# A change to a kernel

A Trainium2 kernel in raw Bass for eight cores. Each change is traced through the code before it is run; then its result is given, and at the end why.

## The kernel

This version passes the check below. Parts that the changes do not touch are left out, as marked.

~~~python
import math
import numpy as np
import ml_dtypes
import concourse.bass as bass
import concourse.mybir as mybir
from concourse.bass_utils import run_bass_kernel_spmd
F32 = mybir.dt.float32
BF16 = mybir.dt.bfloat16
I8 = mybir.dt.int8
AF = mybir.ActivationFunctionType
ALU = mybir.AluOpType
AX = mybir.AxisListType
S = 2048
D = 1024
NT = 16
NCH = 8
H = 16
DHR = 32
DLAT = 256
DFF = 4096
VW = H * 65
EPS_LN = 1e-5
EPS_RMS = 1e-8
EXP_SCALE = float(1.0 / math.sqrt(96.0))
CL_LO = float(np.float32(np.exp(np.float64(-160.0) / math.sqrt(96.0))))
BF = ml_dtypes.bfloat16
WIDTH = {F32: 4, BF16: 2, I8: 1}
def _rope_tables():
    j = np.arange(16, dtype=np.float64)
    inv = 10000.0 ** (-j / 16.0)
    ang = inv[:, None] * np.arange(S, dtype=np.float64)[None, :]
    cos, sin = np.cos(ang), np.sin(ang)
    return (np.ascontiguousarray(np.concatenate([cos, cos] * 4, 0).astype(BF)),
            np.ascontiguousarray(np.concatenate([-sin, sin] * 4, 0).astype(BF)))
def _swapped(perm):
    return perm.reshape(-1, 2, 16)[:, ::-1, :].reshape(-1)
def _qr_perm():
    perm = []
    for h in range(H):
        perm += [h * 32 + 2 * k for k in range(16)]
        perm += [h * 32 + 2 * k + 1 for k in range(16)]
    return np.array(perm)
def _kr_perm():
    return np.array([2 * k for k in range(16)] + [2 * k + 1 for k in range(16)])
def _mask_tri():
    k = np.arange(128)[:, None]
    q = np.arange(128)[None, :]
    return np.ascontiguousarray(np.tile((q >= k).astype(BF), (1, 2)))
class Region:
    def __init__(self, nc, at, end):
        self.nc, self.at, self.end = nc, at, end
    def take(self, name, parts, cols, dt):
        t = self.nc.alloc_sbuf_tensor_at(name, [parts, cols], dt, offset=self.at)
        self.at += -(-cols * WIDTH[dt] // 32) * 32
        assert self.at <= self.end, (name, self.at, self.end)
        return t
class Kern:
    pass
SEMS = ("c_set c_ld w0_ld a_lnx v_xq t_tp v_tp t_pre v_pre v_kr w_at v_p t_pv v_r v_nm "
# ... lines 60 to 62 left out
        "wl3 wl4 wl5 ws0 ws1 ws2 ws3 ws4 ws5 g_k g_p g_n g_r g_r2 g_l1 a_o v_o v_bn v_ag v_add v_bx "
        "v_mx a_n v_r2 v_acc a_sq x0 x1 x2 x3 x4 x5 x6 x7 xr0 xr1 xr2 xr3 c2_ld d_kr d_h d_op v_qr "
        "v_cl v_i a_i t_i a_pre v_bn0 v_mx0 g_l0 g_n0 v_rt w0_kr w_av "
        "v_ps v_pa g_pp g_pn a_pn v_xa v_xs v_xg g_q g_ln a_tp v_ob g_ob v_al g_lt a_t1 a_lv v_nr v_qb ").split()
def allocate(nc, k):
    base = 16512
    top = nc.sbuf_usable_end
    R = Region(nc, base, top)
# ... lines 71 to 74 left out
    k.ones_b = R.take("c_ones_b", 128, 128, BF16)
    k.ones_cf = R.take("c_ones_cf", 128, 1, F32)
    k.small = {}
    k.nb80 = R.take("nb80", 128, 1, F32)
# ... lines 79 to 100 left out
    R = Region(nc, whole, free)
# ... lines 102 to 113 left out
    R = Region(nc, mid, free)
# ... lines 115 to 118 left out
    R = Region(nc, free, top)
# ... lines 120 to 131 left out
    R = Region(nc, mid, mid2)
    k.xin = [R.take(f"xin{i}", 128, D, F32) for i in range(8)]
    R = Region(nc, mid2 + 49152, top)
# ... lines 135 to 138 left out
    k.bn0 = R.take("bn0", 128, 12 * NT, F32)
    R = Region(nc, mid2, top)
    k.w_ob = R.take("w_ob", 128, 8 * D, BF16)
    for b in range(2):
        R = Region(nc, free, top)
        f = k.ffn[b]
        if b == 0:
            f.xT = [R.take(f"xT{b}{p}", 128, 8 * 1024, BF16) for p in range(2)]
        else:
            f.xT = [R.take(f"xT{b}0", 128, 8 * 1024, BF16)]
            k.acc = R.take("sqacc", 128, 1024, F32)
            k.sqd = [R.take("sqd0", 128, 1024, F32)]
            f.wb = [R.take(f"wb{b}{i}", 128, 1024, BF16) for i in range(4)]
        mid = R.at
        f.hbuf = R.take(f"hbuf{b}", 128, 32 * 1024, BF16)
        f.raw = [R.take(f"wraw{b}{i}", 128, 1024, F32) for i in range(NRAW)]
        if b == 0:
            f.wqi = [R.take(f"wqi{b}{i}", 128, 1024, I8) for i in range(2)]
            f.wb = [R.take(f"wb{b}{i}", 128, 1024, BF16) for i in range(NW)]
            f.B16 = R.take("B16", 128, 32, F32)
            k.B2R = R.take("B2R", 128, D, BF16)
            k.row0 = R.take("row0", 128, 128, BF16)
            k.hscr = [R.take(f"hscr{i}", 128, 1024, I8) for i in range(2)]
            k.b1r = R.take("b1r", 32, 128, F32)
            k.b1i = R.take("b1i", 32, 128, I8)
            k.b1f = R.take("b1f", 32, 128, F32)
            k.b2r = R.take("b2r", 1, D, F32)
            k.b2i = R.take("b2i", 1, D, I8)
        else:
            f.xT.append(R.take(f"xT{b}1", 128, 8 * 1024, BF16))
            k.sqd.append(R.take("sqd1", 128, 1024, F32))
            f.wb += [R.take(f"wb{b}{i}", 128, 1024, BF16) for i in (4, 5)]
            f.wqi = [R.take(f"wqi{b}{i}", 128, 1024, I8) for i in range(2)]
        R = Region(nc, mid + 24 * 2048, top)
# ... lines 173 to 175 left out
    R = Region(nc, free, top)
    lo = R.at
    lnT_a = R.take("lnT1a", 128, NCH * 1024, BF16)
    k.pbuf1 = [R.take(f"pbuf1{i}", 128, 1024, BF16) for i in range(NP1)]
# ... lines 180 to 208 left out
    R = Region(nc, mid, mid2)
    k.vwT = [R.take(f"vwT{i}", 128, 8 * 512, BF16) for i in range(2)]
    R = Region(nc, mid4, top)
    k.tp_ln["ln1"] = [R.take(f"tp_ln1{i}", 128, D, BF16) for i in range(2)]
    R = Region(nc, mid2, mid3)
    k.owT = R.take("owT", 128, 8 * D, BF16)
    R = Region(nc, lo, lo + 16384)
    k.obr = R.take("ob_raw", 65, D, F32)
    k.obh = R.take("ob_part", 65, D, BF16)
    R = Region(nc, mid3, mid4)
    k.oR = R.take("ob_rows", 65, D, BF16)
    k.psA = nc.alloc_psum_tensor("psA", [128, 2048], F32)
    k.psB = nc.alloc_psum_tensor("psB", [128, 2048], F32)
LN_BASE = {"ln0": 0, "lnq": 16, "ln1": 32, "lnd": 48}
TP_BASE = {"ln0": 0, "ln1": 16}
def pe_transpose(e, k, tag, t):
    b = LN_BASE[tag]
    pt = k.tp_ps[t % 2]
    e.wait_ge(k.s["a_lnx"], b + t + 1)
    if t >= 2:
        e.wait_ge(k.s["v_tp"], TP_BASE[tag] + t - 1)
    for c in range(NCH):
        m = e.transpose(pt[:, c * 128:(c + 1) * 128],
                        k.tp_ln[tag][t % 2][:, c * 128:(c + 1) * 128], k.identB[:])
    m.then_inc(k.s["t_tp"], 1)
def dve_tp_evac(e, k, tag, fmT, t, per=NT):
    b = LN_BASE[tag]
    e.wait_ge(k.s["t_tp"], b + t + 1)
    e.tensor_copy(fmT[:].rearrange("p (c k) -> p c k", k=per * 128)[:, :, (t % per) * 128:(t % per + 1) * 128],
                  k.tp_ps[t % 2].rearrange("p (c k) -> p c k", k=128)).then_inc(k.s["v_tp"], 1)
NEXT_AT = {2: 0, 3: 1, 5: 2, 6: 3, 8: 4, 9: 5, 11: 6, 12: 7}
def po_pair(k, i):
    return ff_pair(k, i + 1)
# ... lines 242 to 274 left out
def post_transpose(e, k, b, t):
    tag = FF[b]["tag"]
    pt = k.tp_ps[t % 2]
    e.wait_ge(k.s["a_lnx"], LN_BASE[tag] + t + 1)
    if t >= 2:
        e.wait_ge(k.s["a_tp"], 16 * b + t - 1)
    for c in range(NCH):
        m = e.transpose(pt[:, c * 128:(c + 1) * 128],
                        k.tp_ln[tag][t % 2][:, c * 128:(c + 1) * 128], k.identB[:])
    m.then_inc(k.s["t_tp"], 1)
def post_statistics(e, k, b, i):
    f, n = k.ffn[b], 16 * b + i
    bn = k.pbn[i % 2]
    if n >= 2:
        e.wait_ge(k.s["v_pa"], n - 1)
    for h in range(2):
        e.wait_ge(k.s["t_o"], 2 * n + h + 1)
        e.bn_stats(bn[:, h * 6:h * 6 + 6], po_pair(k, i)[:, h * 512:(h + 1) * 512]).then_inc(k.s["v_ps"], 1)
    e.wait_ge(k.s["v_ps"], 2 * n + 2)
    e.bn_aggr(f.pmv[:, 2 * i:2 * i + 2], bn[:]).then_inc(k.s["v_pa"], 1)
def post_residual(e, k, b, i):
    f, x = k.ffn[b], k.xs[:, i * D:(i + 1) * D]
    if b == 0 and i % 4 == 0:
        e.wait_ge(k.s[f"xr{i // 4}"], 64)
    e.wait_ge(k.s["a_pn"], 16 * b + i + 1)
    e.tensor_tensor(x, x, f.o[i % 2][:], ALU.add).then_inc(k.s["v_xa"], 1)
def post_next(e, k, b, i):
    f, n = k.ffn[b], 16 * b + i
    bn = k.xbn[i % 2]
    if n >= 2:
        e.wait_ge(k.s["v_xg"], n - 1)
    e.wait_ge(k.s["v_xa"], n + 1)
    for h in range(2):
        e.bn_stats(bn[:, h * 6:h * 6 + 6], k.xs[:, i * D + h * 512:i * D + (h + 1) * 512]).then_inc(k.s["v_xs"], 1)
    e.wait_ge(k.s["v_xs"], 2 * n + 2)
    e.bn_aggr(f.lmv[:, 2 * i:2 * i + 2], bn[:]).then_inc(k.s["v_xg"], 1)
def post_quantise(e, k, t):
    f = k.ffn[0]
    e.wait_ge(k.s["g_ln"], t + 1)
    if t >= 2:
        e.wait_ge(k.s["a_lnx"], LN_BASE["lnq"] + t - 1)
    e.tensor_scalar(f.xq[t % 2][:], k.xs[:, t * D:(t + 1) * D], f.lmv[:, 2 * t:2 * t + 1],
                    f.lsc[:, t:t + 1], ALU.subtract, ALU.mult).then_inc(k.s["v_xq"], 1)
# ... lines 318 to 344 left out
def post_normalise(e, k, b, i):
    f, n = k.ffn[b], 16 * b + i
    e.wait_ge(k.s["g_pn"], n + 1)
    if n >= 2:
        e.wait_ge(k.s["v_xa"], n - 1)
    e.activation(f.o[i % 2][:], po_pair(k, i), AF.Identity, bias=f.pnm[:, i:i + 1],
                 scale=f.prs[:, i:i + 1]).then_inc(k.s["a_pn"], 1)
def post_rows(e, k, b, t):
    f, tag = k.ffn[b], FF[b]["tag"]
    if t >= 2:
        e.wait_ge(k.s["t_tp"], LN_BASE[tag] + t - 1)
    row = k.tp_ln[tag][t % 2]
    if b == 0:
        e.wait_ge(k.s["v_xq"], t + 1)
        e.activation(row[:], f.xq[t % 2][:], AF.Identity, scale=1.0 / 16.0).then_inc(k.s["a_lnx"], 1)
    else:
        e.wait_ge(k.s["g_ln"], 16 + t + 1)
        e.activation(row[:], k.xs[:, t * D:(t + 1) * D], AF.Identity, bias=f.lnm[:, t:t + 1],
                     scale=f.lsc[:, t:t + 1]).then_inc(k.s["a_lnx"], 1)
def post_turned(e, k, b, t):
    f = k.ffn[b]
    e.wait_ge(k.s["t_tp"], LN_BASE[FF[b]["tag"]] + t + 1)
    e.activation(f.xT[t // 8][:].rearrange("p (c k) -> p c k", k=1024)[:, :, (t % 8) * 128:(t % 8 + 1) * 128],
                 k.tp_ps[t % 2].rearrange("p (c k) -> p c k", k=128), AF.Identity).then_inc(k.s["a_tp"], 1)
# ... lines 369 to 383 left out
def post_roots(e, k, b, i):
    f, n, c = k.ffn[b], 16 * b + i, slice(i, i + 1)
    e.wait_ge(k.s["v_pa"], n + 1)
    e.tensor_scalar(f.pvv[:, c], f.pmv[:, 2 * i + 1:2 * i + 2], EPS_LN, None, ALU.add).then_inc(k.s["g_pp"], 1)
    e.wait_ge(k.s["g_pp"], 2 * n + 1)
    e.tensor_tensor(f.prs[:, c], f.pvv[:, c], k.nhalf[:, 0:1], ALU.pow).then_inc(k.s["g_pp"], 1)
    e.wait_ge(k.s["g_pp"], 2 * n + 2)
    e.tensor_scalar(f.pnm[:, c], f.pmv[:, 2 * i:2 * i + 1], f.prs[:, c], -1.0, ALU.mult,
                    ALU.mult).then_inc(k.s["g_pn"], 1)
# ... lines 393 to 414 left out
def post_gpsimd(e, k, b):
    for i in range(NT):
        post_roots(e, k, b, i)
        if i in NEXT_AT:
            post_scales(e, k, b, NEXT_AT[i])
NP0 = 6
LAG0 = 3
FILL_AT = (2, 7, 12, 17, 22, 27)
def l0_plan():
    items, counts = [], {"a_i": 0, "v_i": 0}
    steps = 0
    def add(kind, sem, **what):
        it = Kern()
        it.kind, it.n, it.slot = kind, len(items), len(items) % 2
        counts[sem] += 1
        it.done = (sem, counts[sem])
        it.f = what
        items.append(it)
        return it
# ... lines 434 to 464 left out
def l0_made(k, kind, j):
    return max(it.done[1] for it in k.l0 if it.kind == kind and it.f["j"] == j)
def l0_steps(k):
    return [it for it in k.l0 if it.kind == "e"]
# ... lines 469 to 534 left out
def l0_pre_bank(k, x):
    return k.psA[:, x * 512:(x + 1) * 512] if x < 4 else k.psB[:, (x - 2) * 512:(x - 1) * 512]
def l0_tensor(e, k):
    e.wait_ge(k.s["c_ld"], 32)
    for nq in range(4):
# ... lines 540 to 542 left out
        for x in range(6):
# ... lines 544 to 550 left out
            for c in range(8):
                mm = e.matmul(l0_pre_bank(k, x), wt[:, c * step + lo:c * step + lo + 128],
                              k.lnT0[:, c * S + nq * 512:c * S + (nq + 1) * 512],
                              start=(c == 0), stop=(c == 7))
            mm.then_inc(k.s["t_pre"], 1)
    items = k.l0
    steps = l0_steps(k)
    def slot_free(it):
        if it.n >= 2:
            sem, val = items[it.n - 2].done
            e.wait_ge(k.s[sem], val)
        elif it.n == 0:
            e.wait_ge(k.s["a_pre"], 8)
            e.wait_ge(k.s["w_at"], 64)
            e.wait_ge(k.s["v_pre"], 16)
    def project(it):
# ... lines 567 to 570 left out
        for g in range(2):
            out = k.psA[:, base + g * 512:base + (g + 1) * 512]
            for lk in range(2):
# ... lines 574 to 585 left out
                mm = e.matmul(out, a, b, start=(lk == 0), stop=(lk == 1))
        mm.then_inc(k.s["t_i"], 1)
    def scores(it):
        slot_free(it)
        j, qb, kc = it.f["j"], it.f["qb"], it.f["kc"]
        if qb == 0 and kc == 0:
            e.wait_ge(k.s["d_op"], 48 * (j + 1))
            e.wait_ge(k.s["d_kr"], 32)
        for hh, (q, kk) in enumerate(((k.qA, k.kA), (k.qB, k.kB))):
            lo = it.slot * 1024 + hh * 512
            mm = e.matmul(k.psA[:, lo + it.off:lo + 512], kk[j % 2][0:96, kc * 128:(kc + 1) * 128],
                          q[j % 2][0:96, qb * 512 + it.off:(qb + 1) * 512], start=True, stop=True)
        mm.then_inc(k.s["t_i"], 1)
    def product(it):
        j, kc = it.f["j"], it.f["kc"]
# ... lines 601 to 616 left out
        for hh in range(2):
            mm = e.matmul(sm[hh * 64:(hh + 1) * 64, it.off:512], k.ones64[:],
                          p[:, hh * 512 + it.off:(hh + 1) * 512], start=it.first, stop=it.last)
        mm.then_inc(k.s["t_pv"], 1)
    for it in items:
        if it.kind != "e":
# ... lines 623 to 629 left out
def l0_vector(e, k):
    e.memset(k.eps[:], EPS_LN).then_inc(k.s["c_set"], 1)
    e.memset(k.ones_f[:], 1.0).then_inc(k.s["c_set"], 1)
    e.memset(k.ones_b[:], 1.0).then_inc(k.s["c_set"], 1)
    e.memset(k.ones_cf[:], 1.0).then_inc(k.s["c_set"], 1)
    e.memset(k.nb80[:], float(-80.0 / math.sqrt(96.0))).then_inc(k.s["c_set"], 1)
    def statistics(t):
        e.wait_ge(k.s[f"x{t % 8}"], 16 * (t // 8 + 1))
        for h in range(2):
            e.bn_stats(k.bn0[:, t * 12 + h * 6:t * 12 + h * 6 + 6],
                       k.xin[t % 8][:, h * 512:(h + 1) * 512]).then_inc(k.s["v_bn0"], 1)
        e.wait_ge(k.s["v_bn0"], 2 * t + 2)
        e.bn_aggr(k.mv0[:, 2 * t:2 * t + 2], k.bn0[:, t * 12:t * 12 + 12]).then_inc(k.s["v_mx0"], 1)
# ... lines 643 to 691 left out
    def it_done(it):
        return k.s[it.done[0]], it.done[1]
    def clamp(it):
        p = k.pbuf[it.e % NP0][:].rearrange("p (h c) -> p h c", c=512)
        e.wait_ge(*it_done(it))
        c = e.tensor_scalar(p[:, :, it.off:512], p[:, :, it.off:512], 1.0, CL_LO, ALU.min, ALU.max)
        if it.f["kc"] < 4 * it.f["qb"]:
            c.then_inc(k.s["v_p"], 1)
            return
        c.then_inc(k.s["v_cl"], 1)
        e.wait_ge(k.s["v_cl"], it.block * 4 + it.f["kc"] - 4 * it.f["qb"] + 1)
        d = p[:, :, it.off:it.off + 128]
        e.tensor_tensor(d, d, k.mask2[:].rearrange("p (h c) -> p h c", c=128), ALU.mult).then_inc(k.s["v_p"], 1)
    def norm(it, part):
        g = it.block
        pv, sm = k.psB[:, (g % 2) * 1024:][:, 0:512], k.psB[:, (g % 2) * 1024 + 512:][:, 0:512]
        rd = k.rden0[g % 2]
        if part < 4:
            e.wait_ge(k.s["t_pv"], it.e + 1)
            c = slice(part * 128, (part + 1) * 128)
            e.reciprocal(rd[:, c], sm[:, c]).then_inc(k.s["v_r"], 1)
            return
        e.wait_ge(k.s["v_r"], 4 * g + 4)
        c0 = it.f["j"] * S + it.f["qb"] * 512
        e.tensor_tensor(k.attn[:, c0:c0 + 512], pv, rd[:], ALU.mult).then_inc(k.s["v_nm"], 1)
    for it in items:
        if it.kind != "e":
            fill(it)
            continue
        clamp(it)
        if todo:
            norm(*todo.pop(0))
        if len(todo) > 3:
            norm(*todo.pop(0))
        if it.e >= LAG0 and steps[it.e - LAG0].last:
            todo += [(steps[it.e - LAG0], part) for part in range(5)]
    todo += [(steps[-1], part) for part in range(5)]
    for x in todo:
        norm(*x)
def l0_scalar(e, k):
    rstd, nmr = k.small["ln0_rstd"], k.small["ln0_nmr"]
    def before(nq):
        for x in range(2):
            e.wait_ge(k.s["t_pre"], 6 * nq + x + 1)
            e.activation(k.c_qb[:, x * S + nq * 512:x * S + (nq + 1) * 512], l0_pre_bank(k, x),
                         AF.Identity).then_inc(k.s["a_pre"], 1)
# ... lines 738 to 749 left out
    for it in k.l0:
        f, slot = it.f, k.psA[:, it.slot * 1024:(it.slot + 1) * 1024]
        if it.kind == "v" and f["kc"] % 2 == 0:
            e.wait_ge(k.s["t_i"], it.n + 1)
            e.activation(k.v0[:, f["kc"] * D:(f["kc"] + 1) * D], slot, AF.Identity).then_inc(k.s["a_i"], 1)
        elif it.kind == "q":
            e.wait_ge(k.s["t_i"], it.n + 1)
            if f["j"] >= 2:
                e.wait_ge(k.s["t_i"], [s for s in steps if s.f["j"] == f["j"] - 2][-1].n + 1)
            e.activation(k.qA[f["j"] % 2][:, f["half"] * 1024:(f["half"] + 1) * 1024], slot,
                         AF.Identity).then_inc(k.s["a_i"], 1)
        elif it.kind == "e":
            e.wait_ge(k.s["t_i"], it.n + 1)
            if it.e >= NP0:
                e.wait_ge(k.s["t_pv"], it.e - NP0 + 1)
            e.activation(k.pbuf[it.e % NP0][:].rearrange("p (h c) -> p h c", c=512)[:, :, it.off:512],
                         slot.rearrange("p (h c) -> p h c", c=512)[:, :, it.off:512], AF.Exp,
                         scale=EXP_SCALE, bias=k.nb80[:]).then_inc(k.s["a_i"], 1)
FF = (dict(tag="lnq", src1="w1t", src2="w2t"), dict(tag="lnd", src1="wupt", src2="wdnt"))
NW, NRAW, AHEAD = 6, 4, 4
TILES = (4, 5, 6, 7, 0, 1, 2, 3)
ADD_AT = (2, 3, 5, 6, 8, 9, 11, 12)
def ff_used(b, p, i):
    if i < 32:
        return "t_up", (b * 2 + p) * 32 + (i // 2) * 2 + 2
    oh, hp = divmod(i - 32, 16)
    return "t_dn", ((b * 2 + p) * 2 + oh) * 23 + (hp + 1 if hp < 15 else 23)
def ff_slot_loads(b, v):
    first = [64 + (s - 64) % NW for s in range(NW)]
    per = [len(range(f, 128, NW)) for f in first]
    s = v % NW
    return 16 * (b * per[s] + (v - first[s]) // NW + 1)
def ff_slot_stores(b, i):
    s = i % NW
    return 16 * (b * len(range(s, 64, NW)) + i // NW + 1)
def ff_source(k, b, i):
    if i < 32:
        hg, kh = divmod(i, 2)
        return k.h[FF[b]["src1"]][kh * 512:(kh + 1) * 512, hg * 256:(hg + 1) * 256].rearrange(
            "(k p) m -> p k m", p=128)
    oh, hp = divmod(i - 32, 16)
    return k.h[FF[b]["src2"]][hp * 256:(hp + 1) * 256, oh * 512:(oh + 1) * 512].rearrange(
        "(k p) m -> p k m", p=128)
def ff_raw(e, k, b, i):
    e.dma_start(out=k.ffn[b].raw[i % NRAW][:].rearrange("p (k m) -> p k m", m=256 if i < 32 else 512),
                in_=ff_source(k, b, i)).then_inc(k.s[f"wr{i % NRAW}"], 16)
def ff_sync(e, k, b):
    f = k.ffn[b]
    if b == 0:
        e.wait_ge(k.s["t_i"], l0_steps(k)[-1].n + 1)
    for i in range(4 if b else 0, 64):
        if i >= NRAW:
            e.wait_ge(k.s["v_q1"], b * 64 + i - NRAW + 1)
        ff_raw(e, k, b, i)
        if i == NRAW - 1:
            e.wait_ge(k.s["v_nm"], 32)
            e.dma_start(out=k.b1r[:], in_=k.h["b1"].rearrange("(c p) -> c p", p=128)).then_inc(k.s["b_ld"], 16)
            e.dma_start(out=k.b2r[:], in_=k.h["b2"].rearrange("(o d) -> o d", o=1)).then_inc(k.s["b_ld"], 16)
    for i in range(64):
        v = 64 + i
        sem, n = ff_used(b, (v - NW) // 64, (v - NW) % 64)
        e.wait_ge(k.s[sem], n)
        if v - NW < 64:
            e.wait_ge(k.s[f"ws{(v - NW) % NW}"], ff_slot_stores(b, v - NW))
        e.wait_ge(k.s[f"ws{i % NW}"], ff_slot_stores(b, i))
        e.dma_start(out=f.wb[v % NW][:], in_=f.wq[i]).then_inc(k.s[f"wl{v % NW}"], 16)
def ff_gpsimd(e, k, b):
    f = k.ffn[b]
    for i in range(64):
        e.wait_ge(k.s["q2"], b * 64 + i + 1)
        e.dma_start(out=f.wq[i], in_=f.wb[i % NW][:]).then_inc(k.s[f"ws{i % NW}"], 16)
        if i % 2 and 7 <= i < 23:
            post_scales(e, k, b, 8 + (i - 7) // 2)
    if b == 0:
        e.wait_ge(k.s["v_q1"], 64)
        for h in range(2):
            e.dma_start(out=k.vwT[h][:].rearrange("p (k m) -> p k m", m=512),
                        in_=k.h["vwt"][:, h * 512:(h + 1) * 512].rearrange("(k p) m -> p k m", p=128)
                        ).then_inc(k.s["w_v"], 16)
    for p in range(2):
        if b == 1:
            ff_rms_root(e, k, p)
        for x in range(10 if b == 0 and p else 8):
            if x < 8:
                ff_root(e, k, b, p, x)
            if b == 0 and p and x >= 2:
                l1_root(e, k, 8 + x - 2)
        if b == 0 and p == 0:
            for n in range(8):
                l1_root(e, k, n)
def ff_root(e, k, b, p, x):
    g, tt = k.s["g_p"], TILES[x]
    n = (b * 2 + p) * 8 + x
    e.wait_ge(k.s["v_ag"], n + 1)
# ... lines 844 to 861 left out
def ff_posts(b, p, x):
    return (p * 8 + x) * 2 if b == 0 else 32 + (p * 8 + x) * 3
def ff_rms_root(e, k, p):
    g = k.s["g_r"]
    e.wait_ge(k.s["v_r2"], p + 1)
    if p:
        e.wait_ge(k.s["g_n"], 24)
# ... lines 869 to 878 left out
    e.wait_ge(k.s["g_r2"], p + 1)
def ff_bank(k, tt):
    return k.psA[:, tt * 512:(tt + 1) * 512] if tt < 4 else k.psB[:, (tt - 4) * 512:(tt - 3) * 512]
def ff_pair(k, u):
    return (k.psA[:, 0:1024], k.psA[:, 1024:2048], k.psB[:, 1024:2048])[u % 3]
def ff_taken(k, b, p, oh, tt):
    x = TILES.index(tt)
    return k.s["a_o" if x % 2 == 0 else "v_o"], ((b * 2 + p) * 2 + oh) * 4 + x // 2 + 1
def ff_wait_unit(e, k, b, p, i):
    if p == 0:
        e.wait_ge(k.s["q2"], b * 64 + i + 1)
    else:
        v = 64 + i
        e.wait_ge(k.s[f"wl{v % NW}"], ff_slot_loads(b, v))
def ff_tensor(e, k, b):
    f = k.ffn[b]
# ... lines 895 to 897 left out
    for p in range(2):
        if p:
            e.wait_ge(k.s["a_tp"], 16 * b + NT)
        for hg in range(16):
            for kh in range(2):
                ff_wait_unit(e, k, b, p, 2 * hg + kh)
            for hx in range(2):
                hc = 2 * hg + hx
                u = p * 32 + hc
                if hc >= 3:
                    e.wait_ge(k.s[evac], b * 64 + u - 2)
                elif p:
                    for tt in ((0, 1), (2, 3), (6, 7))[hc]:
                        e.wait_ge(*ff_taken(k, b, 0, 1, tt))
                else:
                    e.wait_ge(k.s["a_pn"], 16 * b + (15, 16, 14)[hc])
                for th in range(2):
                    for c in range(8):
                        mm = e.matmul(ff_pair(k, hc)[:, th * 512:(th + 1) * 512],
                                      f.wb[(p * 64 + 2 * hg + c // 4) % NW][
                                          :, (c % 4) * 256 + hx * 128:(c % 4) * 256 + hx * 128 + 128],
                                      f.xT[p][:, c * 1024 + th * 512:c * 1024 + (th + 1) * 512],
                                      start=(c == 0), stop=(c == 7))
                mm.then_inc(k.s["t_up"], 1)
            if p == 0 and 3 <= hg < 11:
                if b == 0 and hg == 3:
                    e.wait_ge(k.s["v_b"], 7)
                post_transpose(e, k, b, 5 + hg)
            if b == 0 and p and 7 <= hg < 15:
                l1_transpose(e, k, hg - 7)
        for oh in range(2):
            ff_down(e, k, b, f, p, oh)
def ff_down(e, k, b, f, p, oh):
    evac = "v_up" if b == 0 else "a_up"
    def free(tt):
        if oh:
            e.wait_ge(*ff_taken(k, b, p, 0, tt))
        elif tt in (4, 5):
            if p:
                e.wait_ge(*ff_taken(k, b, p - 1, 1, tt))
                if b == 0:
                    e.wait_ge(k.s["a_t1"], 8)
            else:
                e.wait_ge(k.s["a_tp"], 16 * b + NT)
        else:
            e.wait_ge(k.s[evac], b * 64 + p * 32 + {3: 30, 0: 31, 1: 32}[tt // 2])
    def tile(hc, tt):
        w = f.wb[(p * 64 + 32 + oh * 16 + hc // 2) % NW]
        if hc == 0:
            free(tt)
            if b == 0:
                e.matmul(ff_bank(k, tt), k.row0[:], k.B2R[:, oh * 512:(oh + 1) * 512], start=True, stop=False)
        return e.matmul(ff_bank(k, tt), f.hbuf[:, hc * 1024 + tt * 128:hc * 1024 + (tt + 1) * 128],
                        w[:, (hc % 2) * 512:(hc % 2 + 1) * 512], start=(hc == 0 and b == 1), stop=(hc == 31))
    for hp in range(16):
        ff_wait_unit(e, k, b, p, 32 + oh * 16 + hp)
        late = b == 1 and oh == 1 and hp == 0
        for hx in range(2):
            hc = 2 * hp + hx
            if oh == 0:
                e.wait_ge(k.s["a_up"], b * 64 + p * 32 + hc + 1)
            for tt in TILES:
                if late and tt == TILES[7]:
                    continue
                mm = tile(hc, tt)
                if hc == 31:
                    mm.then_inc(k.s["t_dn"], 1)
        if late:
            tt = TILES[7]
            free(tt)
            e.wait_ge(k.s["v_acc"], p * 32 + 32)
            for x in range(8):
                mm = e.matmul(ff_bank(k, tt)[:, x:x + 1], k.acc[:, x * 128:(x + 1) * 128], k.ones_cf[:],
                              start=True, stop=True)
            mm.then_inc(k.s["t_rm"], 1)
            e.wait_ge(k.s["v_r2"], p + 1)
            for hc in range(2):
                mm = tile(hc, tt)
        if hp < 15:
            mm.then_inc(k.s["t_dn"], 1)
def ff_quant1(e, k, b, f, i):
    e.wait_ge(k.s[f"wr{i % NRAW}"], 16 * (b * 16 + i // NRAW + 1))
    if i >= 2:
        e.wait_ge(k.s["q2"], b * 64 + i - 1)
    scale = 64.0 if b == 0 else k.ainv[:, 0:1] if i < 32 else k.ainv[:, 1:2]
    e.tensor_scalar(f.wqi[i % 2][:], f.raw[i % NRAW][:], scale, None, ALU.mult).then_inc(k.s["v_q1"], 1)
def ff_weight(e, k, b, i):
    ff_quant1(e, k, b, k.ffn[b], i)
    if b == 1:
        ff_quant2_dve(e, k, b, k.ffn[b], i)
def ff_quant2_free(e, k, b, i):
    e.wait_ge(k.s["v_q1"], b * 64 + i + 1)
    if i >= NW:
        sem, n = ff_used(b, 0, i - NW)
        e.wait_ge(k.s[sem], n)
        e.wait_ge(k.s[f"ws{i % NW}"], ff_slot_stores(b, i - NW))
def ff_quant2_act(e, k, b, f, i):
    ff_quant2_free(e, k, b, i)
    e.activation(f.wb[i % NW][:], f.wqi[i % 2][:], AF.Identity, scale=1.0 / 64.0).then_inc(k.s["q2"], 1)
def ff_quant2_dve(e, k, b, f, i):
    ff_quant2_free(e, k, b, i)
    e.tensor_scalar(f.wb[i % NW][:], f.wqi[i % 2][:], 1.0, -1.0, ALU.min, ALU.max).then_inc(k.s["q2"], 1)
def ff_half(f, p, oh, tt):
    mem = f.xT[p][:] if oh == 0 else f.hbuf[:, 23 * 1024:31 * 1024]
    return mem.bitcast(F32)[:, tt * 512:(tt + 1) * 512]
def ff_copy_out(e, k, b, f, p, oh, mine):
    for x, tt in enumerate(TILES):
        if x % 2 != mine:
            continue
        e.wait_ge(k.s["t_dn"], ((b * 2 + p) * 2 + oh) * 23 + 16 + x)
        if mine == 0:
            e.activation(ff_half(f, p, oh, tt), ff_bank(k, tt), AF.Identity).then_inc(k.s["a_o"], 1)
        else:
            e.tensor_copy(ff_half(f, p, oh, tt), ff_bank(k, tt)).then_inc(k.s["v_o"], 1)
def ff_half_stats(e, k, b, f, p, oh, x):
    tt = TILES[x]
    e.wait_ge(*ff_taken(k, b, p, oh, tt))
    e.bn_stats(k.bn[:, tt * 12 + oh * 6:tt * 12 + oh * 6 + 6], ff_half(f, p, oh, tt)).then_inc(k.s["v_bn"], 1)
    if oh:
        n = (b * 2 + p) * 16 + 9 + x
        e.wait_ge(k.s["v_bn"], n)
        if p or b:
            e.wait_ge(k.s["g_n"], (b * 2 + p) * 8)
        e.bn_aggr(k.mv[:, 2 * tt:2 * tt + 2], k.bn[:, tt * 12:tt * 12 + 12]).then_inc(k.s["v_ag"], 1)
def ff_add(e, k, b, f, p, x):
    tt = TILES[x]
    t = p * 8 + tt
    e.wait_ge(k.s["a_n"], (b * 2 + p) * 8 + x + 1)
    for oh in range(2):
        xs = k.xs[:, t * D + oh * 512:t * D + (oh + 1) * 512]
        e.tensor_tensor(xs, xs, ff_half(f, p, oh, tt), ALU.add).then_inc(k.s["v_add"], 1)
    if b == 0:
        n = p * 8 + x
        for oh in range(2):
            e.wait_ge(k.s["v_add"], 2 * n + 1 + oh)
            e.bn_stats(k.bnx[:, oh * 6:oh * 6 + 6], k.xs[:, t * D + oh * 512:t * D + (oh + 1) * 512]
                       ).then_inc(k.s["v_bx"], 1)
        e.wait_ge(k.s["v_bx"], 2 * n + 2)
        e.bn_aggr(k.mvx[:, 2 * t:2 * t + 2], k.bnx[:]).then_inc(k.s["v_mx"], 1)
        e.wait_ge(k.s["v_mx"], n + 1)
def ff_normalise(e, k, b, f, p, x):
    tt = TILES[x]
    e.wait_ge(k.s["g_n"], (b * 2 + p) * 8 + x + 1)
    for oh in range(2):
        o = ff_half(f, p, oh, tt)
        if oh == 0:
            e.wait_ge(*ff_taken(k, b, p, 0, tt))
        m = e.activation(o, o, AF.Identity, bias=k.nm[:, tt:tt + 1], scale=k.rs[:, tt:tt + 1])
    m.then_inc(k.s["a_n"], 1)
def ff_vector(e, k, b):
    f = k.ffn[b]
    for p in range(2):
        for hc in range(32):
# ... lines 1051 to 1065 left out
            else:
                e.wait_ge(k.s["a_sq"], u + 1)
                if hc == 0:
                    if p:
                        e.wait_ge(k.s["t_rm"], 1)
                    e.tensor_copy(k.acc[:], k.sqd[0][:]).then_inc(k.s["v_acc"], 1)
                else:
                    e.wait_ge(k.s["v_acc"], u)
                    e.tensor_tensor(k.acc[:], k.acc[:], k.sqd[u % 2][:], ALU.add).then_inc(k.s["v_acc"], 1)
            if p and hc in ADD_AT:
                ff_add(e, k, b, f, 0, ADD_AT.index(hc))
        for oh in range(2):
            for hp in range(16):
                i = 32 + oh * 16 + hp + AHEAD
                if p == 0 and i < 64:
                    ff_weight(e, k, b, i)
                if oh and hp < 8:
                    ff_half_stats(e, k, b, f, p, 0, hp)
                if b == 1 and oh and hp == 0:
                    e.wait_ge(k.s["t_rm"], p + 1)
                    if p:
                        e.wait_ge(k.s["g_r"], 1)
                    e.tensor_copy(k.ss[:], ff_bank(k, TILES[7])[:, 0:8]).then_inc(k.s["v_r2"], 1)
            ff_copy_out(e, k, b, f, p, oh, 1)
        for x in range(8 + 2 * p):
            if x < 8:
                ff_half_stats(e, k, b, f, p, 1, x)
            if p and x >= 2:
                ff_add(e, k, b, f, 1, x - 2)
def ff_scalar(e, k, b):
    f = k.ffn[b]
    for p in range(2):
        for hc in range(32):
            hg = hc // 2
            u = p * 32 + hc
            if p == 0 and hc % 2 == 0:
                if b == 0:
                    ff_quant2_act(e, k, b, f, hc + AHEAD)
                    ff_quant2_act(e, k, b, f, hc + AHEAD + 1)
# ... lines 1105 to 1108 left out
            if p and hc == 0:
                e.wait_ge(k.s["t_dn"], (b * 2 + 1) * 2 * 23)
            if p and hc == 23:
                e.wait_ge(k.s["v_add"], b * 32 + 16)
            h = f.hbuf[:, hc * 1024:(hc + 1) * 1024]
            if b == 0:
                e.wait_ge(k.s["v_up"], u + 1)
                e.activation(h, k.hscr[u % 2][:], AF.Relu, scale=1.0 / 16.0).then_inc(k.s["a_up"], 1)
            else:
                e.wait_ge(k.s["t_up"], 64 + u + 1)
                e.activation(h, ff_pair(k, hc), AF.Gelu).then_inc(k.s["a_up"], 1)
                e.wait_ge(k.s["a_up"], 64 + u + 1)
                if u >= 2:
                    e.wait_ge(k.s["v_acc"], u - 1)
                e.activation(k.sqd[u % 2][:], h, AF.Square).then_inc(k.s["a_sq"], 1)
            if p and 1 <= hc < 9:
                ff_normalise(e, k, b, f, 0, hc - 1)
            if b == 0 and p and 14 <= hc < 30 and hc % 2 == 0:
                l1_row(e, k, (hc - 14) // 2)
            if b == 0 and p and 17 <= hc and hc % 2:
                l1_turned(e, k, (hc - 17) // 2)
        for oh in range(2):
            for hp in range(16):
                i = 32 + oh * 16 + hp + AHEAD
                if b == 0 and p == 0 and i < 64:
                    ff_quant2_act(e, k, b, f, i)
            ff_copy_out(e, k, b, f, p, oh, 0)
    if b == 1:
        for x in range(8):
            ff_normalise(e, k, b, f, 1, x)
NP1 = 4
LAG1 = 2
ORDER = (0, 1, 2, 3, 4, 8, 9, 5, 10, 11, 6, 12, 7, 13, 14, 15)
PLACE = {u: x for x, u in enumerate(ORDER)}
LATE = {13: 55, 14: 57, 15: 58}
def l1_fill():
    parts = []
    for u in ORDER:
        parts += [(u, c) for c in range(8)] if u < 8 else [(u, None)]
    at = [[] for _ in range(64)]
    for i in range(64):
        n = {2: 3, 3: 0, 6: 2, 9: 2, 13: 2 if i < 48 else 1}.get(i % 16, 1)
        for _ in range(n):
            if parts and (parts[0][0] < 13 or i >= LATE[parts[0][0]]):
                at[i].append(parts.pop(0))
    assert not parts
    return at
def l1_squares():
    at, made = [[] for _ in range(64)], {}
    for i, x in enumerate(l1_fill()):
        for u, c in x:
            made[u] = i
    for x in range(8):
        i = max(made[8 + x] - 5, made[x] + 1, made[6 + x] + 1 if x >= 2 else 0)
        assert i < made[8 + x]
        at[i].append(x)
    return at
def l1_pv_at():
    at = [[] for _ in range(64 + LAG1 + 1)]
    for i in range(64):
        at[i + LAG1 + (1 if i % 16 == 0 else 0)].append(i)
    return at
def l1_tile(n):
    return n // 8 * 8 + TILES[n % 8]
def l1_root(e, k, n):
    t = l1_tile(n)
    g, vv, rstd, nmr = k.s["g_lt"], k.small["ln1_vv"], k.small["ln1_rstd"], k.small["ln1_nmr"]
    c = slice(t, t + 1)
    e.wait_ge(k.s["v_mx"], n + 1)
    e.tensor_scalar(vv[:, c], k.mvx[:, 2 * t + 1:2 * t + 2], EPS_LN, None, ALU.add).then_inc(g, 1)
    e.wait_ge(g, 2 * n + 1)
    e.tensor_tensor(rstd[:, c], vv[:, c], k.nhalf[:, 0:1], ALU.pow).then_inc(g, 1)
    e.wait_ge(g, 2 * n + 2)
    e.tensor_scalar(nmr[:, c], k.mvx[:, 2 * t:2 * t + 1], rstd[:, c], -1.0, ALU.mult,
                    ALU.mult).then_inc(k.s["g_l1"], 1)
def l1_row(e, k, n):
    t = l1_tile(n)
    e.wait_ge(k.s["g_l1"], n + 1)
    if n >= 2:
        e.wait_ge(k.s["t_tp"], LN_BASE["ln1"] + n - 1)
    e.activation(k.tp_ln["ln1"][n % 2][:], k.xs[:, t * D:(t + 1) * D], AF.Identity,
                 bias=k.small["ln1_nmr"][:, t:t + 1], scale=k.small["ln1_rstd"][:, t:t + 1]
                 ).then_inc(k.s["a_lnx"], 1)
def l1_transpose(e, k, n):
    pt = k.tp_ps[n % 2]
    e.wait_ge(k.s["a_lnx"], LN_BASE["ln1"] + n + 1)
    if n in (0, 1, 8, 9):
        e.wait_ge(*ff_taken(k, 0, n // 8, 1, 4 + n % 2))
    if 2 <= n < 10:
        e.wait_ge(k.s["a_t1"], n - 1)
    elif n >= 10:
        e.wait_ge(k.s["v_tp"], TP_BASE["ln1"] + n - 9)
    for c in range(NCH):
        m = e.transpose(pt[:, c * 128:(c + 1) * 128],
                        k.tp_ln["ln1"][n % 2][:, c * 128:(c + 1) * 128], k.identB[:])
    m.then_inc(k.s["t_tp"], 1)
def l1_columns(k, n):
    t = l1_tile(n)
    return k.lnT1[t // 8][:].rearrange("p (c k) -> p c k", k=1024)[:, :, (t % 8) * 128:(t % 8 + 1) * 128]
def l1_turned(e, k, n):
    e.wait_ge(k.s["t_tp"], LN_BASE["ln1"] + n + 1)
    if n == 0:
        e.wait_ge(k.s["v_add"], 16)
    e.activation(l1_columns(k, n), k.tp_ps[n % 2].rearrange("p (c k) -> p c k", k=128),
                 AF.Identity).then_inc(k.s["a_t1"], 1)
V_GROUPS = ([(h, n) for h in range(2) for n in range(8)] + [(h, n) for h in range(2) for n in range(8, 16)])
def l1_value_place(kc):
    return kc if kc < 7 else 15 if kc == 7 else kc - 1
def l1_value(k, kc, lo, n):
    at = l1_value_place(kc) * D + lo
    return k.v1[:, at:at + n]
def l1_sync(e, k):
    for dst, src in ((k.qb8, "qb"), (k.kbp, "kb"), (k.vb8, "vb")):
        e.dma_start(out=dst[:], in_=k.h[src].rearrange("(c p) -> p c", p=128),
                    allow_slow_non_contiguous=True).then_inc(k.s["l1b_ld"], 16)
    e.wait_ge(k.s["t_tp"], LN_BASE["ln1"] + NT)
    for i in range(128):
# ... lines 1226 to 1242 left out
def l1_gpsimd(e, k):
    e.wait_ge(k.s["t_dn"], 92)
    e.memset(k.half[:], 0.5).then_inc(k.s["g_one"], 1)
    e.wait_ge(k.s["g_one"], 1)
# ... lines 1247 to 1267 left out
def l1_unit(k, j, u):
    lo = 1024 + (PLACE[u] % 2) * 512
    return k.psB[:, lo:lo + 512]
def l1_tensor(e, k):
    def values(g):
        h, n = V_GROUPS[g]
        kc = l1_tile(n)
        if g < 4:
            e.wait_ge(*ff_taken(k, 0, 1, 1, g))
        else:
            e.wait_ge(k.s["a_lv"], g - 3)
        if n >= 8 and h == 0:
            e.wait_ge(k.s["v_tp"], TP_BASE["ln1"] + n - 7)
        for dc in range(NCH):
            mm = e.matmul(k.psA[:, (g % 4) * 512:(g % 4 + 1) * 512],
                          k.lnT1[kc // 8][:, dc * 1024 + (kc % 8) * 128:dc * 1024 + (kc % 8 + 1) * 128],
                          k.vwT[h][:, dc * 512:(dc + 1) * 512], start=(dc == 0), stop=(dc == 7))
        mm.then_inc(k.s["t_lv"], 1)
    def bank_free(j, u):
        n = 16 * j + PLACE[u]
        if n >= 2:
            e.wait_ge(k.s["v_f"], n - 1)
    def project(j, u, dc):
# ... lines 1291 to 1300 left out
        if dc == 7:
            mm.then_inc(k.s["t_f"], 1)
    def bound(j, u):
        bank_free(j, u)
        e.wait_ge(k.s["v_sq"], 8 * j + u - 7)
        for hh in range(2):
            mm = e.matmul(l1_unit(k, j, u)[hh * 64:(hh + 1) * 64, :], k.ones_b[:, 0:64], k.sq1[u % 2][:],
                          start=True, stop=True)
        mm.then_inc(k.s["t_f"], 1)
    e.wait_ge(k.s["w_v"], 32)
    for g in range(16):
# ... lines 1312 to 1317 left out
    for x, u in enumerate(ORDER):
        if u >= 8:
            bound(0, u)
        else:
            if x == 0:
                e.wait_ge(*ff_taken(k, 0, 1, 1, 6))
                e.wait_ge(*ff_taken(k, 0, 1, 1, 7))
            for dc in range(NCH):
                project(0, u, dc)
# ... lines 1327 to 1332 left out
    def scores(j, i):
# ... lines 1334 to 1339 left out
        for hh in range(2):
            r = hh * 64
            mm = e.matmul(k.psA[:, (n % 2) * 1024 + hh * 512: (n % 2) * 1024 + (hh + 1) * 512],
                          kp[r:r + 64, kc * 128:(kc + 1) * 128], qp[r:r + 64, b * 512:(b + 1) * 512],
                          start=True, stop=True)
        mm.then_inc(k.s["t_s"], 1)
    def product(j, i):
        n, b, kc = 64 * j + i, i // 16, i % 16
# ... lines 1348 to 1355 left out
        for hh in range(2):
            mm = e.matmul(k.psB[hh * 64:(hh + 1) * 64, 512:1024], k.ones64[:],
                          p[:, hh * 512:(hh + 1) * 512], start=(kc == 0), stop=(kc == 15))
        mm.then_inc(k.s["t_pv1"], 1)
    for j in range(8):
        for i in range(64):
# ... lines 1362 to 1373 left out
            if j == 7 and i == 40:
                e.wait_ge(k.s["v_ab"], 128)
                e.matmul(k.psB[0:1, 1024:1152], k.ones_cf[:], k.alA[:], start=True,
                         stop=True).then_inc(k.s["t_af"], 1)
            if j == 7 and i == 46:
                e.wait_ge(k.s["v_al"], 4)
                e.matmul(k.psB[:, 1536:1538], k.ones_f[0:1, :], k.atot[:, 2:4], start=True,
                         stop=True).then_inc(k.s["t_af"], 1)
    for i in range(LAG1 + 1):
        for x in pv_at[64 + i]:
            product(7, x)
def l1_vector(e, k):
# ... lines 1386 to 1392 left out
    def project(j, u):
        q, nq = u < 4, u % 4
        dst = (k.qp if q else k.kp)[j % 2]
        if u == 0 and j >= 2:
            e.wait_ge(k.s["t_s"], 64 * (j - 1))
        e.wait_ge(k.s["t_f"], 16 * j + PLACE[u] + 1)
        e.tensor_scalar(dst[:, nq * 512:(nq + 1) * 512], l1_unit(k, j, u), 0.125 if q else 1.0,
                        (k.qb8 if q else k.kbp)[:, j:j + 1], ALU.mult, ALU.add).then_inc(k.s["v_f"], 1)
    def square(j, x):
        src = (k.qp if x < 4 else k.kp)[j % 2]
        if x >= 2:
            e.wait_ge(k.s["t_f"], 16 * j + PLACE[6 + x] + 1)
        elif j:
            e.wait_ge(k.s["t_f"], 16 * (j - 1) + PLACE[14 + x] + 1)
        e.wait_ge(k.s["v_f"], 16 * j + PLACE[x] + 1)
        a = src[:, (x % 4) * 512:(x % 4 + 1) * 512]
        e.tensor_tensor(k.sq1[x % 2][:], a, a, ALU.mult).then_inc(k.s["v_sq"], 1)
    def largest(j, x):
        e.wait_ge(k.s["t_f"], 16 * j + PLACE[8 + x] + 1)
        e.reduce_max(k.mx[:, x:x + 1], l1_unit(k, j, 8 + x), axis=AX.X).then_inc(k.s["v_f"], 1)
        if x == 7:
            if j:
                e.wait_ge(k.s["g_nb"], j)
            vm = k.s["v_mm"]
            e.wait_ge(k.s["v_f"], 16 * j + 16)
            e.reduce_max(k.mm2[:, 0:1], k.mx[:, 0:4], axis=AX.X).then_inc(vm, 1)
            e.reduce_max(k.mm2[:, 1:2], k.mx[:, 4:8], axis=AX.X).then_inc(vm, 1)
            e.wait_ge(vm, 2 * j + 2)
            e.tensor_tensor(k.mm2[:, 2:3], k.mm2[:, 0:1], k.mm2[:, 1:2], ALU.mult).then_inc(k.s["v_m2"], 1)
    for u in ORDER:
# ... lines 1423 to 1428 left out
        elif 8 <= u < 14:
            square(0, u - 6)
    def norm(g, part):
        j, b = g // 4, g % 4
        if part == 0:
# ... lines 1434 to 1448 left out
    def piece(i):
        e.wait_ge(k.s[f"al{i % 2}"], 16 * (i // 2 + 1))
        e.reduce_sum(k.alA[:, i:i + 1], k.alw[i % 2][:], axis=AX.X,
                     apply_absolute_value=True).then_inc(k.s["v_ab"], 1)
    def alpha_sums():
        va = k.s["v_al"]
        e.wait_ge(k.s["t_af"], 1)
        e.tensor_copy(k.arow[:], k.psB[0:1, 1024:1152]).then_inc(va, 1)
        e.wait_ge(va, 1)
        e.reduce_sum(k.atot[:, 0:2], k.arow[:].rearrange("o (w c) -> o w c", w=2), axis=AX.X).then_inc(va, 1)
        e.wait_ge(va, 2)
        e.reciprocal(k.atot[:, 2:4], k.atot[:, 0:2]).then_inc(va, 1)
        e.wait_ge(va, 3)
        e.tensor_scalar(k.atot[:, 2:4], k.atot[:, 2:4], float(D * DFF), None, ALU.mult).then_inc(va, 1)
# ... lines 1463 to 1507 left out
    for part in range(1, 7):
        norm(31, part)
def l1_scalar(e, k):
    def value(g):
        h, n = V_GROUPS[g]
        e.wait_ge(k.s["t_lv"], g + 1)
        if g == 16:
            e.wait_ge(k.s["v_add"], 32)
        e.activation(l1_value(k, l1_tile(n), h * 512, 512), k.psA[:, (g % 4) * 512:(g % 4 + 1) * 512],
                     AF.Identity).then_inc(k.s["a_lv"], 1)
# ... lines 1518 to 1537 left out
def sync_program(e, k):
    l0_sync(e, k)
    ff_sync(e, k, 0)
    l1_sync(e, k)
    ff_sync(e, k, 1)
    for n in range(NT):
        t = n // 8 * 8 + TILES[n % 8]
        e.wait_ge(k.s["v_add"], 32 + 2 * n + 2)
        e.dma_start(out=k.out[t * 128:(t + 1) * 128, :], in_=k.xs[:, t * D:(t + 1) * D]).then_inc(k.s["st_x"], 16)
    e.wait_ge(k.s["st_x"], 16 * NT)
def gpsimd_program(e, k):
    l0_gpsimd(e, k)
    post_gpsimd(e, k, 0)
    ff_gpsimd(e, k, 0)
    l1_gpsimd(e, k)
    post_gpsimd(e, k, 1)
    ff_gpsimd(e, k, 1)
    e.wait_ge(k.s["st_x"], 16 * NT)
def tensor_program(e, k):
    l0_tensor(e, k)
    post_tensor(e, k, 0)
    ff_tensor(e, k, 0)
    l1_tensor(e, k)
    post_tensor(e, k, 1)
    ff_tensor(e, k, 1)
def vector_program(e, k):
    l0_vector(e, k)
    post_vector(e, k, 0)
    ff_vector(e, k, 0)
    l1_vector(e, k)
    post_vector(e, k, 1)
    ff_vector(e, k, 1)
def scalar_program(e, k):
    l0_scalar(e, k)
    post_scalar(e, k, 0)
    ff_scalar(e, k, 0)
    l1_scalar(e, k)
    post_scalar(e, k, 1)
    ff_scalar(e, k, 1)
def build():
# ... lines 1578 to 1581 left out
    for n, shp in (("x", [S, D]), ("w_dq", [D, DLAT]), ("w_uq", [DLAT, D]),
# ... lines 1583 to 1590 left out
        k.h[n] = nc.dram_tensor(n, shp, F32, kind="ExternalInput").ap()
    for n, shp in (("identB", [128, 128]), ("cos", [128, S]), ("sin", [128, S]), ("mask2", [128, 256])):
        k.h[n] = nc.dram_tensor(n, shp, BF16, kind="ExternalInput").ap()
    k.out = nc.dram_tensor("xout", [S, D], F32, kind="ExternalOutput").ap()
    k.ffn = [None, None]
    allocate(nc, k)
    for b in range(2):
        k.ffn[b].wq = nc.dram_tensor(f"wq{b}_scr", [64, 128, 1024], BF16, kind="Internal").ap()
    psB = k.psB
    k.s = {n: nc.alloc_semaphore(n) for n in SEMS}
# ... lines 1601 to 1610 left out
_BUILD_CACHE = {}
def _get(builder, name):
    if name not in _BUILD_CACHE:
        _BUILD_CACHE[name] = builder()
    return _BUILD_CACHE[name]
def kernel(**inputs):
    f32 = lambda a: np.ascontiguousarray(np.asarray(a, dtype=np.float32))
    x = f32(inputs["L0_attn_x"])
    _ = inputs.get("L1_attn_mask")
# ... lines 1620 to 1625 left out
    common = dict(
# ... lines 1627 to 1630 left out
        w_kr=np.ascontiguousarray(np.tile(w_kr[:, kp], (1, 4))),
        w_krs=np.ascontiguousarray(np.tile(w_kr[:, _swapped(kp)], (1, 4))), w_o=f32(inputs["L0_attn_W_O"]),
# ... lines 1633 to 1651 left out
~~~

## The check

Each version is built for the chip and then run in the instruction-level simulator with its race detector on. The run must end, and the outputs must be finite and agree with the reference within bounds. A version can fail by a data race, a semaphore race, a deadlock, NaN or inf, wrong values, a read of memory that it has not written, or a refusal by the build. The simulator fills memory that was never written with NaN and refuses most reads of bytes that still belong to an earlier tile.

## Change 1, to the kernel above

~~~diff
--- before.py
+++ after.py
@@ -151,6 +151,7 @@
             f.wb = [R.take(f"wb{b}{i}", 128, 1024, BF16) for i in range(4)]
         mid = R.at
         f.hbuf = R.take(f"hbuf{b}", 128, 32 * 1024, BF16)
+        f.last = b == 1
         f.raw = [R.take(f"wraw{b}{i}", 128, 1024, F32) for i in range(NRAW)]
         if b == 0:
             f.wqi = [R.take(f"wqi{b}{i}", 128, 1024, I8) for i in range(2)]
@@ -773,7 +774,7 @@
     if i < 32:
         return "t_up", (b * 2 + p) * 32 + (i // 2) * 2 + 2
     oh, hp = divmod(i - 32, 16)
-    return "t_dn", ((b * 2 + p) * 2 + oh) * 23 + (hp + 1 if hp < 15 else 23)
+    return "t_dn", ((b * 2 + p) * 2 + oh) * 23 + (hp + 1 if hp < 15 else 19 if b and p and oh else 23)
 def ff_slot_loads(b, v):
     first = [64 + (s - 64) % NW for s in range(NW)]
     per = [len(range(f, 128, NW)) for f in first]
@@ -805,13 +806,15 @@
             e.wait_ge(k.s["v_nm"], 32)
             e.dma_start(out=k.b1r[:], in_=k.h["b1"].rearrange("(c p) -> c p", p=128)).then_inc(k.s["b_ld"], 16)
             e.dma_start(out=k.b2r[:], in_=k.h["b2"].rearrange("(o d) -> o d", o=1)).then_inc(k.s["b_ld"], 16)
-    for i in range(64):
-        v = 64 + i
-        sem, n = ff_used(b, (v - NW) // 64, (v - NW) % 64)
+    for v in range(64, 144 if b else 128):
+        i = v - 64 if v < 128 else v - 80
+        sem, n = ff_used(b, (v - NW) // 64, (v - NW) % 64) if v - NW < 128 else (
+            "t_dn", 161 + 19 + v - NW - 128 + 1)
         e.wait_ge(k.s[sem], n)
         if v - NW < 64:
             e.wait_ge(k.s[f"ws{(v - NW) % NW}"], ff_slot_stores(b, v - NW))
-        e.wait_ge(k.s[f"ws{i % NW}"], ff_slot_stores(b, i))
+        if v < 128:
+            e.wait_ge(k.s[f"ws{i % NW}"], ff_slot_stores(b, i))
         e.dma_start(out=f.wb[v % NW][:], in_=f.wq[i]).then_inc(k.s[f"wl{v % NW}"], 16)
 def ff_gpsimd(e, k, b):
     f = k.ffn[b]
@@ -925,8 +928,12 @@
                 post_transpose(e, k, b, 5 + hg)
             if b == 0 and p and 7 <= hg < 15:
                 l1_transpose(e, k, hg - 7)
-        for oh in range(2):
-            ff_down(e, k, b, f, p, oh)
+        ff_down(e, k, b, f, p, 0)
+        if b and p:
+            for part in range(2):
+                ff_down_last(e, k, f, part)
+        else:
+            ff_down(e, k, b, f, p, 1)
 def ff_down(e, k, b, f, p, oh):
     evac = "v_up" if b == 0 else "a_up"
     def free(tt):
@@ -975,6 +982,36 @@
                 mm = tile(hc, tt)
         if hp < 15:
             mm.then_inc(k.s["t_dn"], 1)
+def ff_down_last(e, k, f, part):
+    def tile(hc, tt):
+        w = f.wb[(112 + part * 16 + hc // 2) % NW]
+        return e.matmul(ff_bank(k, tt), f.hbuf[:, hc * 1024 + tt * 128:hc * 1024 + (tt + 1) * 128],
+                        w[:, (hc % 2) * 512:(hc % 2 + 1) * 512], start=(hc == 0), stop=(hc == 31))
+    for hp in range(16):
+        v = 112 + part * 16 + hp
+        e.wait_ge(k.s[f"wl{v % NW}"], ff_slot_loads(1, v))
+        for hx in range(2):
+            hc = 2 * hp + hx
+            for tt in TILES[4 * part:4 * part + 4]:
+                if hc == 0:
+                    if tt == TILES[7]:
+                        e.wait_ge(k.s["v_r2"], 2)
+                    else:
+                        e.wait_ge(*ff_taken(k, 1, 1, 0, tt))
+                mm = tile(hc, tt)
+                if hc == 31:
+                    mm.then_inc(k.s["t_dn"], 1)
+        if part == 0 and hp == 0:
+            mm.then_inc(k.s["t_dn"], 1)
+            tt = TILES[7]
+            e.wait_ge(*ff_taken(k, 1, 1, 0, tt))
+            e.wait_ge(k.s["v_acc"], 64)
+            for x in range(8):
+                mm = e.matmul(ff_bank(k, tt)[:, x:x + 1], k.acc[:, x * 128:(x + 1) * 128], k.ones_cf[:],
+                              start=True, stop=True)
+            mm.then_inc(k.s["t_rm"], 1)
+        elif hp < 15:
+            mm.then_inc(k.s["t_dn"], 1)
 def ff_quant1(e, k, b, f, i):
     e.wait_ge(k.s[f"wr{i % NRAW}"], 16 * (b * 16 + i // NRAW + 1))
     if i >= 2:
@@ -998,13 +1035,20 @@
     ff_quant2_free(e, k, b, i)
     e.tensor_scalar(f.wb[i % NW][:], f.wqi[i % 2][:], 1.0, -1.0, ALU.min, ALU.max).then_inc(k.s["q2"], 1)
 def ff_half(f, p, oh, tt):
+    if f.last and p and oh and tt in TILES[:4]:
+        return f.raw[(tt - TILES[0]) // 2][:, (tt - TILES[0]) % 2 * 512:((tt - TILES[0]) % 2 + 1) * 512]
     mem = f.xT[p][:] if oh == 0 else f.hbuf[:, 23 * 1024:31 * 1024]
     return mem.bitcast(F32)[:, tt * 512:(tt + 1) * 512]
-def ff_copy_out(e, k, b, f, p, oh, mine):
-    for x, tt in enumerate(TILES):
+def ff_summed(b, p, oh, x):
+    if b and p and oh:
+        return 161 + (x // 4) * 19 + 16 + x % 4
+    return ((b * 2 + p) * 2 + oh) * 23 + 16 + x
+def ff_copy_out(e, k, b, f, p, oh, mine, lo=0, hi=8):
+    for x in range(lo, hi):
+        tt = TILES[x]
         if x % 2 != mine:
             continue
-        e.wait_ge(k.s["t_dn"], ((b * 2 + p) * 2 + oh) * 23 + 16 + x)
+        e.wait_ge(k.s["t_dn"], ff_summed(b, p, oh, x))
         if mine == 0:
             e.activation(ff_half(f, p, oh, tt), ff_bank(k, tt), AF.Identity).then_inc(k.s["a_o"], 1)
         else:
@@ -1086,7 +1130,17 @@
                     if p:
                         e.wait_ge(k.s["g_r"], 1)
                     e.tensor_copy(k.ss[:], ff_bank(k, TILES[7])[:, 0:8]).then_inc(k.s["v_r2"], 1)
-            ff_copy_out(e, k, b, f, p, oh, 1)
+            if not (b and p and oh):
+                ff_copy_out(e, k, b, f, p, oh, 1)
+        if b and p:
+            for part in range(2):
+                ff_copy_out(e, k, b, f, p, 1, 1, 4 * part, 4 * part + 4)
+                for x in range(4 * part, 4 * part + 6):
+                    if x < 4 * part + 4:
+                        ff_half_stats(e, k, b, f, p, 1, x)
+                    if x >= 4 * part + 2:
+                        ff_add(e, k, b, f, 1, x - 2)
+            continue
         for x in range(8 + 2 * p):
             if x < 8:
                 ff_half_stats(e, k, b, f, p, 1, x)
@@ -1132,10 +1186,13 @@
                 i = 32 + oh * 16 + hp + AHEAD
                 if b == 0 and p == 0 and i < 64:
                     ff_quant2_act(e, k, b, f, i)
-            ff_copy_out(e, k, b, f, p, oh, 0)
+            if not (b and p and oh):
+                ff_copy_out(e, k, b, f, p, oh, 0)
     if b == 1:
-        for x in range(8):
-            ff_normalise(e, k, b, f, 1, x)
+        for part in range(2):
+            ff_copy_out(e, k, b, f, 1, 1, 0, 4 * part, 4 * part + 4)
+            for x in range(4 * part, 4 * part + 4):
+                ff_normalise(e, k, b, f, 1, x)
 NP1 = 4
 LAG1 = 2
 ORDER = (0, 1, 2, 3, 4, 8, 9, 5, 10, 11, 6, 12, 7, 13, 14, 15)
~~~

### Trace

1. The hunks in order.
 - `f.last = b == 1`: a Python flag on each FFN object.
 - `ff_used`: for b=1, p=1, oh=1, unit hp=15, the `t_dn` offset becomes 19 instead of 23.
 - `ff_sync`: for b=1 the reload loop runs v=64..143. Units 128..143 re-read `f.wq[48..63]` into `wb[v % 6]` and raise `wl*`.
 - `ff_tensor`: the last down half (b=1, p=1, oh=1) becomes two calls of `ff_down_last`.
 - `ff_down_last`: part 0 sums tiles 4,5,6,7 and part 1 sums tiles 0,1,2,3. It touches the banks, `t_dn`, `t_rm`.
 - `ff_half`: tiles 4..7 of that half live in `raw[0]` and `raw[1]`.
 - `ff_summed` and `ff_copy_out`: new `t_dn` targets and a range lo..hi.
 - `ff_vector` and `ff_scalar`: the tail is done in two parts.

2. `t_dn` counts. Seven earlier halves give 7*23 = 161.
 Part 0: hp=0 increments once in the `if part == 0 and hp == 0` branch, hp=1..14 fourteen times in the `elif`, and hc=31 four times. That is 19, ending at 180.
 Part 1: fifteen plus four, ending at 199.
 `ff_summed`: x=0 gives 177, x=3 gives 180, x=4 gives 196, x=7 gives 199. At hp=15 the counter stands at 176 before the first hc=31 tile, so x=0 is 177, as required. In part 1 it stands at 195, so x=4 is 196. The counts agree.
 Other fixed uses of `t_dn` in print, 92 in `l1_gpsimd` and 138 in `ff_scalar`, lie below 161.

3. Reload slots. Does each load wait for the right last reader?
 v=118: v-NW=112, so `ff_used(1,1,48)` gives 161+1=162, set by the last tile of hp=0.
 v=127: v-NW=121, hp=9, 171. v=133: v-NW=127, hp=15, 161+19=180, the last hc=31 tile of part 0.
 v=134: v-NW=128, 161+19+1=181, part 1 hp=0. v=143: v-NW=137, 190, hp=9.
 Each increment sits on the last matmul of its unit. The Trainium skill's TensorEngine page states that matmuls start and complete in program order, so the count covers every read of that unit.
 The hp=0 increment in part 0 is placed on `mm` before the `k.acc` matmuls, so it too follows both hx trips.

4. Load counts. `ff_slot_loads(1, v)` is `16 * (per[s] + (v - first[s]) // NW + 1)`.
 For v=128, s=2: first[2] = 64 + (-62 % 6) = 68; (128-68)//6+1 = 11, the eleventh load of that slot in block 1 (68, 74, ..., 128). For v=143, s=5: first is 65, 78//6+1=14, and 65..143 in sixes has fourteen members.
 `per` counts block 0's loads only, which still end at 127. Two loads on one `wl` are never in flight together: load v+6 waits for a `t_up` or `t_dn` that follows the tensor engine's wait on load v.

5. Source data of the second reload. i = v-80 gives 48..63, the oh=1 units, and part 1 uses v = 128 + hp, so `wq[48+hp]`.
 The `ws` wait is skipped for v >= 128. Is the store ordered? The same queue waited `ws{i % NW}` for the same i at v-16, and `wq` is written only in `ff_gpsimd`, once per unit. Closed.
 `wb` stores by gpsimd matter only for v-NW < 64, long past.

6. `ff_down_last` banks. Part 0 at hc=0 waits `ff_taken(k, 1, 1, 0, tt)` for banks 4..7, then starts with start=True. After hp=0 it waits for bank 3 to be emptied and `v_acc` >= 64 (32 per p, two p), then writes columns 0..7 of bank 3 and raises `t_rm` to 2.
 The vector engine waits `t_rm` >= 2 and `g_r` >= 1, copies to `k.ss` and raises `v_r2` to 2. Part 1 waits `v_r2` >= 2 before tile 3's first matmul. Banks 0..2 wait for their oh=0 copies.
 While part 1 writes banks 0..3, the copies of part 0 read banks 4..7 of `psB`. The banks differ, so the collision rule of the Trainium skill's PSUM page is kept.
 Every tile's accumulation runs hc=0..31 in its own bank with one start, and the column sums in bank 3 are finished before tile 3 starts, so no group clears another's bits while that one is open.

7. hbuf and the new place of the results. Part 1 still reads all of `hbuf`, so tiles 4..7 must not go to chunks 23..30.
 `(tt - TILES[0]) // 2` maps 4,5 to `raw[0]` and 6,7 to `raw[1]`, columns 0..511 or 512..1023, F32. This matches [128,512] in shape and dtype for the copy, `bn_stats`, activation and add.
 Tiles 0..3 go to chunks 23..26 at `t_dn` 196..199. By then every hc<=30 matmul of part 1 is complete, and later tiles read only chunk 31.

8. Is `raw` free? Block 1 fills `raw[0]`/`raw[1]` last with units 60 and 61, read by `ff_quant1` in p=0. That read raises `v_q1`, `ff_quant2_dve` waits for it and raises `q2`, the tensor engine waits `q2` in `ff_wait_unit`, and `t_dn` 177 follows. ScalarE's and VectorE's writes wait for `t_dn` 177..180, so they come after both the DMA write (through `wr`) and the quantiser's read.
 In memory, `raw` follows `hbuf`; `xT[1]`, `sqd1`, `wb4`, `wb5` and `wqi` follow `raw` in one region, so none of them overlaps it. The allocations at `mid + 24 * 2048` are left out; the post stage that the printed names there suggest ends in p=0.

9. Vector tail. At oh=1 the hp loop still runs `ff_half_stats` for oh=0 and the `k.ss` copy; only the copy-out is deferred.
 Part 0 copies x=1,3, then stats x=0..3 wait `a_o` 29, 30 and `v_o` 29, 30: ((3*2)+1)*4 + x//2 + 1. ScalarE's copies in order 0,2,4,6 meet those values.
 `v_bn` target 48+9+x: eight oh=0 statistics plus x+1, correct in the order 0..7.
 The range 4*part..4*part+5 makes adds 0..3 in part 0 and 4..7 in part 1, with x-2 never repeated. `v_add` keeps its order, as the output DMAs expect. The `continue` ends the last p.

10. Deadlock. Add 0 waits `a_n` 25; ScalarE's normalise 0 waits `g_n` 25; `ff_root` waits `v_ag` 25, raised by stats 0, which come before the add on VectorE. `ff_rms_root(1)` before it waits `v_r2` 2 and `g_n` 24, both earlier. Its remaining lines and those of `ff_root` are left out.
 The adds delay part 1's copies, but part 1 of the tensor engine waits only for oh=0 copies, `v_r2` and loads. ScalarE starts part 1's copies after normalise 3, which needs stats 0..3 and nothing of part 1. No cycle appears.
 The sync queue's extra loads wait on `t_dn` up to 190, which needs loads up to v=137; load v=143 needs no later one. The output DMAs come after on the same queue, delayed only.

11. In-place normalise. For oh=1 the activation has no direct wait on VectorE's copy of odd tiles. It waits `g_n`, which follows `v_ag`, which follows `v_bn` after `ff_taken`. That orders both the copy and the statistics read before the write to `raw`. The add waits `a_n`, raised on the second activation.

12. Weighing. No fault was met. The riskiest new access is the write of tiles 4..7 into `raw[0]` and `raw[1]` while part 1 still runs; the `t_dn` 177..180 wait behind `q2` closes it. The tightest count, slot release at 180, agrees by hand. The left-out allocation and root lines leave a small doubt. The forecast is a pass.

Verdict before the run: it passes the check (chance of passing: 90 in 100).

### Result

The version passed the check. It also gave the right result on a Trainium2 chip.

## Why change 1 passed

A near version failed with a data race:

~~~text
RaceCondition: Single-core race (core 0)
READ(hbuf1_185) without proper synchronization with prior op WRITE(hbuf1_185) which is Activation instruction #1369, but this READ is only synchronized with Activation instructions through #1365.
Prior Instruction I-26263 : ACT Activation out=[dt.float32@hbuf1_185_set+13824:[[16384, 128], [1, 512]]] in=[dt.float32@hbuf1_185_set+13824:[[16384, 128], [1, 512]], dt.float32@s_nm_59_set+4:[[8, 128], [1, 1]], dt.float32@s_rs_58_set+4:[[8, 128], [1, 1]], 0] func=ActivationFunctionType.Identity  update:S[a_n]++1
[cut]
~~~

From that version to this one:

~~~diff
--- before.py
+++ after.py
@@ -152,4 +152,5 @@
         mid = R.at
         f.hbuf = R.take(f"hbuf{b}", 128, 32 * 1024, BF16)
+        f.last = b == 1
         f.raw = [R.take(f"wraw{b}{i}", 128, 1024, F32) for i in range(NRAW)]
         if b == 0:
@@ -1035,4 +1036,6 @@
     e.tensor_scalar(f.wb[i % NW][:], f.wqi[i % 2][:], 1.0, -1.0, ALU.min, ALU.max).then_inc(k.s["q2"], 1)
 def ff_half(f, p, oh, tt):
+    if f.last and p and oh and tt in TILES[:4]:
+        return f.raw[(tt - TILES[0]) // 2][:, (tt - TILES[0]) % 2 * 512:((tt - TILES[0]) % 2 + 1) * 512]
     mem = f.xT[p][:] if oh == 0 else f.hbuf[:, 23 * 1024:31 * 1024]
     return mem.bitcast(F32)[:, tt * 512:(tt + 1) * 512]
~~~

Splitting the last half makes the results of tiles 4 to 7 ready while part 1 still reads the first 512 columns of every chunk of `hbuf` for tiles 0 to 3. The old home of those results is `f.hbuf[:, 23 * 1024:31 * 1024]`, one chunk per tile, so tile 4 falls on chunk 27, still a live operand. The line that keeps it right is `return f.raw[(tt - TILES[0]) // 2][...]`, enabled by `f.last = b == 1`. Both are exactly what the near version lacks.

Its message fits. The write `hbuf1_185_set+13824` in fp32 is 11776 + 4*512*1, that is 11776 + 2048: tile 4, and bf16 element 27648 is the start of chunk 27. The nm and rs operands at `+4` also name tile 4, and the update is `a_n`, so the writer is the `ff_normalise` activation. The reader is cut; it is likely a part 1 matmul at hc=27, which waits for no such activation. `ff_add` waits `a_n`, so it is ordered.

The rule comes from the code and the message: a buffer may be overwritten only after its last reader. Tiles 0 to 3 may still use chunks 23 to 26, because their copies wait for `t_dn` 196 to 199, after every hc<=30 matmul.

The trace in hindsight. The forecast was right. Steps 7 and 8 decided it: step 7 saw that tiles 4..7 must leave `hbuf`, and step 8 showed `raw` free through `wr`, `v_q1`, `q2` and `t_dn` 177. One clause of step 7 is too wide: part 1 does not read all of `hbuf`, only columns 0 to 511 of each chunk, since it takes `tt * 128` for tiles 0 to 3. Its conclusion stands, because one result in fp32 fills a whole chunk and so covers those columns. 

Recounted: 161+19 = 180 and 199 at the end; releases 162, 171, 180, 181, 190; loads 11 and 14; `a_n` 25.

Step 8 guessed that the left-out allocations at `mid + 24 * 2048` are idle by then, and steps 10 and 11 rest partly on unprinted lines of `ff_root` and `ff_rms_root`. The race-checked run settles those doubts for this version; the chip run gave the right result too.

To carry over. When a loop is split so that some results finish before the rest of the loop has read its operands, check whether the results' old storage overlays those operands. Then trace the new storage's last reader to the wait ahead of the first write.
